# A change to a kernel

A Trainium2 kernel in raw Bass. Each change is traced through the code before it is run; then its result is given, and at the end why.

## The inputs

From the reference program:

~~~python
kernel_name = 'mk_seq_postln_d2_jaxref_r4_633cd6'
~~~

The reference program's inputs, by name, type and shape:

~~~text
L0_attn_x: float32 [4, 1024, 256]
L0_attn_A: float32 [16]
L0_attn_W_b: float32 [16, 256]
L0_attn_b_b: float32 [16]
L0_attn_W_c: float32 [256, 16]
L0_attn_b_c: float32 [256]
L0_attn_D: float32 [256]
L0_attn_W_t: float32 [1, 256]
L0_attn_b_t: float32 [1]
L0_attn_W_o: float32 [256, 256]
L0_attn_b_o: float32 [256]
L0_ffn_Wg: float32 [256, 8]
L0_ffn_W1: float32 [8, 256, 512]
L0_ffn_b1: float32 [8, 512]
L0_ffn_W2: float32 [8, 512, 256]
L0_ffn_b2: float32 [8, 256]
L1_attn_ln_w: float32 [256]
L1_attn_ln_b: float32 [256]
L1_attn_W_qkv: float32 [256, 768]
L1_attn_b_qkv: float32 [768]
L1_attn_W_proj: float32 [256, 256]
L1_attn_b_proj: float32 [256]
L1_ffn_w_gate: float32 [704, 256]
L1_ffn_w_up: float32 [704, 256]
L1_ffn_w_down: float32 [256, 704]
~~~

## The kernel

This version passes the check below. Parts that the changes do not touch are left out, as marked.

~~~python
from contextlib import ExitStack
import numpy as np
import concourse.bass as bass
from concourse import mybir
F32 = mybir.dt.float32
F32R = mybir.dt.float32r
U32 = mybir.dt.uint32
ALU = mybir.AluOpType
ACT = mybir.ActivationFunctionType
AX = mybir.AxisListType
P = 128
B, S, D = 4, 1024, 256
N = 16
TT = S // P
DC = D // P
HALF = 512
NH = S // HALF
E, HID = 8, 512
HC = HID // P
HEADS, DH = 16, 16
NP = HEADS // 2
NB = 4
CH = P // DH
KT = S // P
STACK = 3 * DH
MROWS = STACK + 2
ROW = 64
LEAD = 12
# ... lines 29 to 39 left out
TILES = 2 * B * S // ST + E - 1
# ... lines 41 to 45 left out
class Flow:
    def __init__(self, sem, per):
        self.sem, self.per, self.seen = sem, per, 0
    def inc(self, ins, times=1, by=1):
        ins.then_inc(self.sem, by)
        self.seen += times * by
    def wait(self, eng, b, n, ahead=0):
        eng.wait_ge(self.sem, b * self.per + (ahead * self.per + n))
class Count:
    def __init__(self, sem):
        self.sem, self.seen = sem, 0
    def inc(self, ins, by=1):
        ins.then_inc(self.sem, by)
        self.seen += by
    def wait(self, eng, n):
        eng.wait_ge(self.sem, n)
def transformer(nc, xT, state_cols, WtT, WbT, Wc4, WoT, Dv, bo, sel, Wg, W1, b1, W2, b2, rev,
                lnw_d, lnb_d, Wqkv, bqkv_d, Wproj, bproj, w_gate, w_up, w_down, ident_d, out):
    ctx = ExitStack()
    with ctx:
        def sb(name, shape, dt=F32):
            return ctx.enter_context(nc.sbuf_tensor(name, shape, dt))
        def sem(name):
            return ctx.enter_context(nc.semaphore(name))
# ... lines 70 to 75 left out
        lnw = sb("lnw", [P, DC])
        lnb = sb("lnb", [P, DC])
# ... lines 78 to 84 left out
        X = sb("X", [P, TT, D])
        XT = sb("XT", [P, DC, S])
# ... lines 87 to 90 left out
        ve = sb("ve", [P, 2, TT])
# ... lines 92 to 94 left out
        rstd = sb("rstd", [P, 2, TT])
# ... lines 96 to 100 left out
        nmr = sb("nmr", [P, 2, TT])
# ... lines 102 to 109 left out
        bounds = sb("bounds", [P, S * B // ST])
# ... lines 111 to 118 left out
        full = sb("full", [P, E, S * B // ST])
# ... lines 120 to 138 left out
        Qs = sb("Qs", [P, NB, S], F32R)
        Ks = sb("Ks", [P, NB, S], F32R)
        Qh = sb("Qh", [P, DC, S], F32R)
        Kh = sb("Kh", [P, DC, S], F32R)
        Ql1 = sb("Ql1", [P, S], F32R)
        Kl1 = sb("Kl1", [P, S], F32R)
        V = sb("V", [P, KT, HEADS, 32])
        Pb = sb("Pb", [P, 2, 4, HALF])
        OT = sb("OT", [P, 4, S])
# ... lines 148 to 151 left out
        ones = sb("ones", [2, S])
        rc = sb("rc", [P, 2, HEADS])
        Vf = V[:, :, :, :].rearrange("p k h c -> p (k h c)")
        OTf = OT[:, :, :].rearrange("p g s -> p (g s)")
        Pf = [Pb[:, k, :, :].rearrange("p g n -> p (g n)") for k in range(2)]
        R2 = Vf[:, 0:TT * D].rearrange("p (t d) -> p t d", t=TT)
# ... lines 158 to 160 left out
        xTb = [v[:, 2 * S * k:2 * S * (k + 1)].rearrange("p (c s) -> p c s", c=DC) for v in (OTf, Pbf) for k in range(2)]
        hh_sb = Kl1[:, :].bitcast(F32)
        aa = Vf[:, 3 * S:4 * S]
        bu = Vf[:, S:2 * S]
        Xa = [X[:, :, :], Qhf.rearrange("p (t d) -> p t d", t=TT)]
        W1t = [Pf[k][:, 0:2 * HID].rearrange("p (c n) -> p c n", c=DC) for k in range(2)]
        W2t = [Pf[k][:, 2 * HID:].rearrange("p (c d) -> p c d", d=D) for k in range(2)]
        Xm = [OTf[:, k * SA * D:(k + 1) * SA * D].rearrange("p (a d) -> p a d", a=SA) for k in range(3)]
        XTm = [OTf[:, (3 + k) * DC * ST:(4 + k) * DC * ST].rearrange("p (c n) -> p c n", c=DC) for k in range(1)]
        HTm = [OTf[:, (2 + k) * HC * ST:(3 + k) * HC * ST].rearrange("p (c n) -> p c n", c=HC) for k in range(2)]
        Ym = [Vf[:, S + k * SA * D:S + (k + 1) * SA * D].rearrange("p (a d) -> p a d", a=SA) for k in range(2)]
        b2t = [Vf[:, 2 * S + k * D:2 * S + (k + 1) * D] for k in range(2)]
        XTm.append(Vf[:, 3 * S:3 * S + DC * ST].rearrange("p (c n) -> p c n", c=DC))
        entry = lambda v, n: v.rearrange("p (n w) -> p n w", n=2 * TT)
        lowhot = [entry(v, P) for v in (OTf[:, 0:2 * S], OTf[:, 2 * S:], Vf[:, 0:2 * S], Vf[:, 2 * S:])]
        highhot = [entry(v[:, 0:2 * TT * COLS], COLS) for v in (
            Khf, XT[:, :, :].rearrange("p c s -> p (c s)"), X[:, :, :].rearrange("p t d -> p (t d)"), Qhf)]
# ... lines 178 to 186 stand in the diff
        ON = [Pb[:, k, 0, 0:D] for k in range(2)]
        MT = XT
        XQ = Pf[0]
        XW = Pf[1][:, TT * D // 2:]
        SGb, Hb, qn_h, qm_h, HQ = (OTf[:, k * I:(k + 1) * I] for k in range(5))
        HT = Pf[1][:, 0:IC * P].rearrange("p (c n) -> p c n", c=IC)
        qmx = sb("qmx", [P, TT * D // BLK])
        qsc = sb("qsc", [P, TT * D // BLK])
        qin = sb("qin", [P, TT * D // BLK])
        PS = ctx.enter_context(nc.psum_tensor("PS", [P, 8, HALF], F32))
        def h_dram(name, shape):
            return nc.dram_tensor(name, shape, F32, kind="Internal").ap()
        x_mid = h_dram("x_mid", [B * S, D])
        y_slot = h_dram("y_slot", [TILES * ST, D])
        s_const = sem("s_const")
        s_pro = sem("s_pro")
        s_proA = sem("s_proA")
        s_scan = sem("s_scan")
        s_proT = sem("s_proT")
        s_wq = sem("s_wq")
        s_wld = [sem(f"s_wld{w}") for w in range(3)]
        s_late = sem("s_late")
        s_wqn = sem("s_wqn")
# ... lines 210 to 230 stand in the diff
            "l0", "ve", "rs", "nm", "xn", "lc", "rd", "df", "ee", "mk", "rk", "ah", "lw", "lh", "ix", "py", "mid0", "mid1",
            "tab", "b1", "w1a", "w1b", "w2a", "w2b", "xa", "xb", "xc", "b2a", "b2b", "wgs", "wgc", "gt", "gte", "gw", "hm", "ht", "hte", "hw",
            "tp", "te", "hp", "hr", "yp", "ye", "sta", "stb")}
        spare = {k: sem("s_held_" + k) for k in ("sp", "pool", "act", "dve", "pe")}
        def hold(eng, name):
            eng.sem_inc(spare[name], 1)
        def unit_slot(n):
            return n + max(0, n - 4) // UN
        def turn_slot(p):
            return UN * (p + 1) + 4 + p if p + 1 < NP else SLOTS - 1
        def slot_bank(i):
            return (4, 5, 6, 0, 1, 2)[i % 6] if i < UN else 4 + (i - UN) % 3
# ... lines 243 to 248 stand in the diff
        wc_sb = Vf[:, 128:192].rearrange("p (c n) -> p c n", c=DC)
        wo_sb = Vf[:, 192:192 + 2 * D].rearrange("p (c n) -> p c n", c=DC)
        cols = sb("cols", [P, 7])
        bo_sb = sb("bo_sb", [1, D])
        sel_sb = sb("sel_sb", [1, 32])
        WN = [Khf[0:WP, :].rearrange("p (t k) -> p t k", t=WT),
              XT[:, :, :].rearrange("p c s -> p (c s)")[0:WP, :].rearrange("p (t k) -> p t k", t=WT),
              X[:, :, :].rearrange("p t d -> p (t d)")[:, 0:DC * I].rearrange("p (t k) -> p t k", t=DC)]
        WQ1, WQ2 = Ql1[:, :].bitcast(F32), Kl1[:, :].bitcast(F32)
# ... lines 258 to 270 left out
        def _(sp):
            def load(dst, src, done=s_const):
                sp.dma_start(dst, src).then_inc(done, 16)
# ... lines 274 to 283 left out
            for b in range(B):
                sp.dma_start(xTb[b], xT.rearrange("(c p) s -> p c s", p=P)[:, :, b * S:(b + 1) * S]).then_inc(s_wq, 16)
            load(b1_sb[:, :], b1, s_late)
            load(rev_sb[:, :, :], rev.rearrange("p (t e) -> p t e", t=TT), s_late)
            load(lnw[:, :], lnw_d, s_late)
            load(lnb[:, :], lnb_d, s_late)
# ... lines 290 to 295 left out
            for b in range(B):
                C["xn"].wait(sp, TT * (b + 1))
                C[f"mid{b % 2}"].inc(sp.dma_start(x_mid[b * S:(b + 1) * S, :].rearrange("(t p) d -> p t d", p=P), Xa[b % 2]), by=16)
# ... lines 299 to 337 left out
            for k in range(NB):
                for a in range(2):
                    sp.dma_start(Ks[ROW * a + STACK:ROW * a + MROWS, k, :].bitcast(F32), ones[:, :]).then_inc(s_one, 16)
            with sp.Fori(0, B) as b:
                for p in range(NP):
                    k = p % NB
                    if p == NB:
                        F["qkv"].wait(sp, b, 8)
                    if p >= NB:
                        F["bp"].wait(sp, b, 2 * KT * (p - NB + 1))
                    for dst, high, parts in ((Qs, Qh, (0, 1, 0)), (Ks, Kh, (0, 0, 1))):
                        low = Ql if dst is Qs else Kl
                        if p == 0:
                            F["qkv"].wait(sp, b, 2 if dst is Qs else 4)
                        for a in range(2):
# ... lines 353 to 355 left out
                            for row, part in enumerate(parts):
                                at = ROW * a + row * DH
                                F[f"stk{k}"].inc(sp.dma_start(dst[at:at + DH, k, :].bitcast(F32), lo if part else hi), by=16)
                F["xa"].wait(sp, b, TT - 2 + TT // 2)
                F["xd"].wait(sp, b, 2 + TT // 2)
                hold(sp, "sp")
                F["outd"].inc(sp.dma_start(out.rearrange("(n p) d -> p n d", p=P)[:, bass.ds(b * TT, TT), :],
                                           X[:, :, :]), by=16)
                F["outd"].wait(sp, b, 16)
                sp.sem_inc(F["xfree"].sem, 1)
                F["xfree"].seen += 1
            sp.wait_ge(F["outd"].sem, 16 * B)
        @block.gpsimd
        def _(pool):
# ... lines 370 to 377 left out
            for q in range(2):
                C[f"mid{q}"].wait(pool, 16 * B // 2)
            C["ix"].wait(pool, 2)
            for k in range(TILES):
                if k >= 3:
                    C["tp"].wait(pool, k - 2)
                for a in range(SA):
                    C[("xa", "xb", "xc")[k % 3]].inc(pool.indirect_dma_start(
                        Xm[k % 3][:, a, :], None, x_mid[:, :], bass.IndirectOffsetOnAxis(idx[:, SA * k + a:SA * k + a + 1], 0)), by=16)
# ... lines 387 to 407 stand in the diff
                    F["sld"].wait(pool, b, turn_slot(p) + 1)
                    if p >= NB:
                        F["bp"].wait(pool, b, 2 * KT * (p - NB + 1))
                    hold(pool, "pool")
                    for a in range(2):
                        for hl in range(2):
                            r, at = ROW * a + STACK + hl, (2 * a + hl) * TT
# ... lines 415 to 420 stand in the diff
            act.preload_act_table_set("natural_log_exp_and_others")
            act.wait_ge(s_const, N_CONST)
            C["gt"].wait(act, 1)
            C["gte"].inc(act.activation(XT[:, 0, 0:HALF], PS[:, 4, :], ACT.Copy))
            act.wait_ge(s_proT, 1)
            C["hm"].inc(act.activation(Hm, PS[:, 7, 0:D], ACT.Copy))
            act.wait_ge(s_proT, 2)
            act.wait_ge(s_pro, 2)
            act.activation(aa.rearrange('p (h n) -> p h n', h=NH), PS[:, 0:2, :], ACT.Exp, scale=-1.0, bias=cols[:, 6:7]).then_inc(s_proA, 1)
            act.activation(bu.rearrange('p (h n) -> p h n', h=NH), PS[:, 2:4, :], ACT.Identity, bias=cols[:, 2:3]).then_inc(s_proA, 1)
            C["ht"].wait(act, 1)
            C["hte"].inc(act.activation(XT[:, 1, 0:D], PS[:, 6, 0:D], ACT.Copy))
            C["gw"].wait(act, 1)
            C["gw"].inc(act.activation(Gm[:, :, D:DW], PS[:, 5, E:E + DC * E].rearrange("p (c e) -> p c e", c=DC), ACT.Copy))
            C["hw"].wait(act, 1)
            for b in range(B):
                ins = act.activation(Hz[32 * b:32 * b + 32, b, D:DW], PS[32 * b:32 * b + 32, 5, 4 * E:5 * E], ACT.Copy)
            C["hw"].inc(ins)
            act.wait_ge(s_scan, 1)
            act.activation(aa[:, :], aa[:, :], ACT.Exp, scale=cols[:, 0:1]).then_inc(s_proA, 1)
            def normalise(h):
                b, q = h // 2, h // 2 % 2
                C["ve"].wait(act, h + 1)
                C["rs"].inc(act.activation(lnv[:, 0, 0:4], ve[:, 0, 0:4], ACT.Ln))
                C["rs"].wait(act, 2 * h + 1)
                C["rs"].inc(act.activation(y0[:, 0, 0:4], lnv[:, 0, 0:4], ACT.Exp, scale=-0.5))
                C["nm"].wait(act, h + 1)
                if b >= 2 and h % 2 == 0:
                    C[f"mid{q}"].wait(act, 16 * (b // 2))
                for t in range(4):
                    C["xn"].inc(act.activation(Xa[q][:, 4 * (h % 2) + t, :], PS[:, 4 * (h % 2) + t, 0:D], ACT.Identity,
                                               scale=rsA[:, 4 * (h % 4) + t:4 * (h % 4) + t + 1],
                                               bias=nmA[:, 4 * (h % 4) + t:4 * (h % 4) + t + 1]))
# ... lines 454 to 459 left out
            def x_turned(k):
# ... lines 461 to 463 left out
                C["te"].inc(act.activation(XTm[k % 2], PS[:, 0, :].rearrange("p (c n) -> p c n", c=DC), ACT.Copy))
            x_turned(0)
            C["b1"].wait(act, 1)
            for k in range(TILES):
                if k >= 2:
                    C["yp"].wait(act, SA * (k - 1))
                for hc in range(HC):
                    C["hp"].wait(act, HC * k + hc // 2 * 2 + 2)
                    C["hr"].inc(act.activation(HTm[k % 2][:, hc, :], PS[:, 2 + 2 * (k % 2) + hc // 2, hc % 2 * ST:(hc % 2 + 1) * ST],
                                               ACT.Relu, bias=b1t[:, k, hc:hc + 1]))
                if k + 1 < TILES:
                    x_turned(k + 1)
                if k in w_tile:
                    n = w_tile.index(k)
# ... lines 478 to 492 stand in the diff
                    F["ov"].inc(act.activation(OP[:, p, :], PS[:, 7, :], ACT.Copy))
                def late_norm(i):
                    F["vel"].wait(act, b, i + 1)
                    F["rsl"].inc(act.activation(ll[:, :], vl[:, :], ACT.Ln))
                    F["rsl"].wait(act, b, 2 * i + 1)
                    F["rsl"].inc(act.activation(yl[:, :], ll[:, :], ACT.Exp, scale=-0.5))
                    F["nml"].wait(act, b, i + 1)
# ... lines 500 to 529 stand in the diff
                    for kt in range(KT):
                        for qh in range(2):
                            n = 2 * (KT * p + kt) + qh
                            F["bp"].wait(act, b, n + 1)
                            if n >= 4:
                                F["pv"].wait(act, b, (n - 4) // 2 + 1)
                            F["ex"].inc(act.activation(Pb[:, kt % 2, 2 * qh:2 * qh + 2, :],
                                                       PS[:, 2 * qh:2 * qh + 2, :], ACT.Exp, scale=0.25))
# ... lines 538 to 543 stand in the diff
                        ins = act.activation(MT[:, c, n * P:(n + 1) * P], PS[:, 4 + n % 2, c * P:(c + 1) * P],
                                             ACT.Identity, bias=bqkv[:, 2 * DC + c:2 * DC + c + 1])
                    F["mt"].inc(ins)
                late_norm(0)
                for k in range(2):
                    F["trp"].wait(act, b, 4 + k + 1)
                    w = 2 - k
                    for t in range(2 * k, 2 * k + w):
                        ins = act.activation(XT[:, :, t * P:(t + 1) * P],
                                             PS[:, 4 + k, t % 2 * D:(t % 2 + 1) * D].rearrange("p (c n) -> p c n", c=DC), ACT.Copy)
                    F["xt"].inc(ins)
# ... lines 555 to 562 left out
                for t in range(TT):
                    if t + 1 < TT:
                        silu(t + 1)
                    else:
                        act.preload_act_table_set("natural_log_exp_and_others")
                    F["htp"].wait(act, b, t + 1)
                    if t + 3 < TT:
                        n = t + 3
                        F["xl"].inc(act.activation(XT[:, :, n * P:(n + 1) * P],
                                                   PS[:, 5, D:2 * D].rearrange("p (c n) -> p c n", c=DC), ACT.Copy))
                    if t:
                        F["dp"].wait(act, b, t)
# ... lines 575 to 584 stand in the diff
        @block.tensor
        def _(pe):
            pe.wait_ge(s_const, N_CONST)
            for b in range(B):
                for c in range(DC):
                    pe.matmul(PS[32 * b:32 * b + 32, 7, 0:D], wc_sb[:, c, :], wo_sb[:, c, :], start=(c == 0), stop=False)
                ins = pe.matmul(PS[32 * b:32 * b + 32, 7, 0:D], sel_sb[:, :], bo_sb[:, :], start=False, stop=True)
            ins.then_inc(s_proT, 1)
            pe.wait_ge(s_pro, 6)
            for c in range(DC):
# ... lines 595 to 601 left out
            for m, w in enumerate((wt_sb, wb_sb)):
                for h in range(NH):
                    for c in range(DC):
                        for b in range(B):
                            ins = pe.matmul(PS[32 * b:32 * b + 32, 2 * m + h, :], w[:, c, :],
                                            xTb[b][:, c, h * HALF:(h + 1) * HALF], start=(c == 0), stop=(c == DC - 1),
# ... lines 608 to 626 left out
            def state_out(h):
# ... lines 628 to 630 left out
                for q in range(4):
                    if h >= 2:
                        C["xn"].wait(pe, 4 * (h - 2) + q + 1)
# ... lines 634 to 638 left out
            def warm(n, bank):
                for _ in range(n):
                    ins = pe.matmul(PS[:, bank, :], ident[:, :], wqkv[:, 0, 0:HALF], start=True, stop=True)
            def ranks(g):
                h = 4 + 2 * g
                C["mk"].wait(pe, g + 1)
                C["xn"].wait(pe, 4 * h + 2)
# ... lines 646 to 664 left out
            def x_turn(k):
                pe.wait_ge(C[("xa", "xb", "xc")[k % 3]].sem, 16 * SA * (k // 3 + 1))
# ... lines 667 to 672 left out
            def first_layer(k):
                C["te"].wait(pe, k + 1)
                pe.wait_ge(C["w1a" if k % 2 == 0 else "w1b"].sem, 16 * (k // 2 + 1))
# ... lines 676 to 683 left out
            def second_layer(k):
                C["hr"].wait(pe, HC * (k + 1))
                pe.wait_ge(C["w2a" if k % 2 == 0 else "w2b"].sem, 16 * (k // 2 + 1))
# ... lines 687 to 709 left out
            pe.wait_ge(s_one, 1 + 16 * 2 * NB)
            with pe.Fori(0, B) as b:
                def turn(src, base, wait):
                    for u in range(4):
                        c, th = u // 2, u % 2
                        for q in range(4):
                            t = 4 * th + q
                            if c == 0 and wait is not None:
                                F["zn"].wait(pe, b, wait + t + 1)
                            ins = pe.transpose(PS[:, u, q * P:(q + 1) * P], src[:, t, c * P:(c + 1) * P], ident[:, :])
                        F["trp"].inc(ins)
                turn(ZN, 0, 0)
                F["xt"].wait(pe, b, 4)
                for u in range(8):
                    c, w, th = u // 4, (u % 4) // 2, u % 2
                    if u >= 4:
                        F["qkv"].wait(pe, b, u - 3)
                    for kc in range(DC):
                        if w:
                            tokens = XT[:, kc, th * HALF:(th + 1) * HALF].rearrange("p (i q) -> p i q", q=P)
                        else:
                            tokens = XT[:, kc, :].rearrange("p (i h q) -> p h i q", h=2, q=P)[:, th, :, :]
# ... lines 732 to 735 left out
                def values(t):
                    if t >= 2:
                        F["vv"].wait(pe, b, t - 1)
                    for kc in range(DC):
                        ins = pe.matmul(PS[:, 7 - 4 * (t % 2), 0:D], XT[:, kc, t * P:(t + 1) * P], wqkv[:, kc, 2 * D:3 * D],
                                        start=(kc == 0), stop=(kc == DC - 1))
                    F["vp"].inc(ins)
                def score_max(n):
                    p, r = n // UN, n % UN
                    t, kh, a = r // 4, r % 4 // 2, r % 2
                    if r == 0:
                        F[f"stk{p % NB}"].wait(pe, b, (p // NB + 1) * STK)
# ... lines 748 to 750 left out
                    rows = slice(ROW * a, ROW * a + STACK)
                    F["slp"].inc(pe.matmul(PS[:, slot_bank(i), :], Qs[rows, p % NB, t * P:(t + 1) * P],
                                           Ks[rows, p % NB, kh * HALF:(kh + 1) * HALF], start=True, stop=True))
# ... lines 754 to 760 left out
                def maxima(upto):
                    while issued[0] < min(upto, NP * UN):
# ... lines 763 to 767 left out
                        if issued[0] == NP * UN:
                            turn_max(NP - 1)
                def transposed_scores(p, kt, qh):
# ... lines 771 to 773 left out
                    for a in range(2):
                        rows = slice(ROW * a, ROW * a + MROWS)
                        ins = pe.matmul(PS[:, 2 * qh + a, :], Ks[rows, p % NB, kt * P:(kt + 1) * P],
                                        Qs[rows, p % NB, qh * HALF:(qh + 1) * HALF], start=True, stop=True)
# ... lines 778 to 795 left out
                F["vv"].wait(pe, b, TT)
                F["vm"].wait(pe, b, 1)
                maxima(UN + LEAD)
                for m in range(NP * KT):
# ... lines 800 to 802 left out
                    ahead = UN + LEAD + 4 * m
                    transposed_scores(p, kt, 0)
                    maxima(ahead + 2)
                    transposed_scores(p, kt, 1)
                    maxima(ahead + 3)
                    if m:
                        weigh(m - 1)
                    maxima(ahead + 4)
                weigh(NP * KT - 1)
                F["ov"].wait(pe, b, NP)
                def heads_turn(i):
                    if i >= 2:
                        F["on"].wait(pe, b, 2 * i - 2)
                    for p in range(NP):
# ... lines 817 to 846 left out
                def gate_up(t):
                    if t:
                        F["hh"].wait(pe, b, t)
                    if t >= 3:
                        F["xl"].wait(pe, b, t - 2)
                    else:
                        F["xt"].wait(pe, b, 4 + t // 2 + 1)
                    for w, wT in enumerate((wgT, wuT)):
                        for a in range(2):
                            for c in range(DC):
                                ins = pe.matmul(PS[:, 2 * w + a, 0:IH], XT[:, c, t * P:(t + 1) * P],
# ... lines 858 to 869 left out
                F["trp"].inc(x_tile_turn(1, 4, D))
                gate_up(0)
                F["trp"].inc(x_tile_turn(2, 5, 0))
                for t in range(TT):
# ... lines 874 to 878 left out
                    if t == 0:
                        F["xt"].wait(pe, b, 4 + 2)
                    elif t + 2 < TT:
                        F["xl"].wait(pe, b, t)
# ... lines 883 to 890 left out
        def _(dve):
# ... lines 892 to 915 left out
            dve.sem_inc(s_scan, 1)
# ... lines 917 to 920 left out
            pro(dve.tensor_scalar(bounds[:, :], lane[:, 0:S * B // ST], float(ST), None, ALU.mult))
            pro(dve.tensor_reduce(token[:, 0:1], below[:, :], AX.X, ALU.add))
# ... lines 923 to 929 left out
            dve.sem_inc(s_scan, 1)
            def norm(h):
# ... lines 932 to 938 left out
                C["ve"].inc(dve.tensor_scalar(ve[:, 0, 0:4], mv[:, 0:4, 1], LN_EPS, None, ALU.add))
                C["lc"].inc(dve.tensor_copy(rt[:, 0, 4 * (h % 4):4 * (h % 4) + 4, :], PS[:, 4 * (h % 2):4 * (h % 2) + 4, D:DW]))
                C["rs"].wait(dve, 2 * h + 2)
                r = rsA[:, 4 * (h % 4):4 * (h % 4) + 4]
                pro(dve.tensor_tensor(yt[:, 0, 0:4], y0[:, 0, 0:4], y0[:, 0, 0:4], ALU.mult))
                pro(dve.tensor_tensor(yt[:, 0, 0:4], yt[:, 0, 0:4], ve[:, 0, 0:4], ALU.mult))
                pro(dve.tensor_scalar(yt[:, 0, 0:4], yt[:, 0, 0:4], -0.5, 1.5, ALU.mult, ALU.add))
                pro(dve.tensor_tensor(r, yt[:, 0, 0:4], y0[:, 0, 0:4], ALU.mult))
                C["nm"].inc(dve.scalar_tensor_tensor(nmA[:, 4 * (h % 4):4 * (h % 4) + 4], mv[:, 0:4, 0], -1.0, r, ALU.mult, ALU.mult))
# ... lines 948 to 952 left out
            def choose(g):
                C["lc"].wait(dve, 4 * (g + 1))
                for k in range(2):
                    L = a(0) if k == 0 else a(3)
                    pro(dve.tensor_reduce(one(k), L, AX.X, ALU.max))
                    pro(dve.tensor_tensor(a(1), L, bc(k), ALU.is_equal))
                    pro(dve.tensor_tensor(a(1), a(1), rv, ALU.mult))
                    pro(dve.tensor_reduce(one(2 + k), a(1), AX.X, ALU.max))
# ... lines 961 to 967 left out
            def place(g):
# ... lines 969 to 977 left out
                for k in range(2):
                    pro(dve.tensor_copy(which[:, bb, k, :], one(2 + k).rearrange("p (b t) -> p b t", t=TT)))
                    pro(dve.tensor_reduce(posr[:, bb, k, :], pick[:, k, :, :].rearrange("p (b t) e -> p b t e", t=TT), AX.X, ALU.add))
# ... lines 981 to 983 left out
                if g == 0:
                    dve.sem_inc(C["lw"].sem, 1)
                    C["lw"].seen += 1
# ... lines 987 to 1021 left out
            NB16 = S * B // ST
            pro(dve.tensor_tensor(full[:, :, :], count[:, :].unsqueeze(2).to_broadcast([P, E, NB16]),
                                  bounds[:, :].unsqueeze(1).to_broadcast([P, E, NB16]), ALU.is_gt))
            pro(dve.tensor_reduce(tiles_of[:, :], full[:, :, :], AX.X, ALU.add))
# ... lines 1026 to 1034 left out
            pro(dve.tensor_reduce(flat(which), wide, AX.X, ALU.add))
            pro(dve.tensor_tensor(flat(posr), flat(posr), flat(which), ALU.add))
            pro(dve.tensor_copy(flat(posy), flat(posr)))
            C["py"].seen += 1
            dve.sem_inc(C["py"].sem, 1)
# ... lines 1040 to 1043 left out
            pro(dve.tensor_reduce(tv[:, :], past[:, :, 0:E - 1], AX.X, ALU.add))
            pro(dve.tensor_copy(tab[:, :], tv[0:1, :]))
            dve.sem_inc(C["tab"].sem, 1)
# ... lines 1047 to 1056 left out
            for e in range(E):
                dst = tmp1 if e else b1t
                pro(dve.tensor_tensor(dst[:, :, :], hot[:, :, e].unsqueeze(2).to_broadcast([P, TILES, HC]),
# ... lines 1060 to 1062 left out
            dve.sem_inc(C["b1"].sem, 1)
            def quant(src, parts, n, dst, xn, m):
# ... lines 1065 to 1067 left out
                yield dve.tensor_reduce(qmx[0:parts, 0:nb], v3(src), AX.X, ALU.max, apply_absolute_value=True)
# ... lines 1069 to 1071 left out
                yield dve.tensor_tensor(v3(xn), v3(src), bc(qin), ALU.mult)
                yield dve.tensor_scalar(m.bitcast(U32), xn.bitcast(U32), 0x7FFFFFFF, None, ALU.bitwise_and)
                yield dve.tensor_scalar(m, m, 1.0, STEP, ALU.max, ALU.mult)
                yield dve.tensor_tensor(xn, xn, m, ALU.add)
                yield dve.tensor_tensor(xn, xn, m, ALU.subtract)
                yield dve.tensor_tensor(v3(dst), v3(xn), bc(qsc), ALU.mult)
            def weight_quant():
                for w in range(3):
# ... lines 1080 to 1086 left out
                            yield
                    dve.sem_inc(s_wqn, 1)
            later = weight_quant()
            for k in range(TILES):
                for _ in range(2):
                    next(later, None)
                C["yp"].wait(dve, SA * (k + 1))
                dve.wait_ge(C["b2a" if k % 2 == 0 else "b2b"].sem, 16 * (k // 2 + 1))
                if k >= 2:
                    dve.wait_ge(C["sta" if k % 2 == 0 else "stb"].sem, 16 * (k // 2))
# ... lines 1097 to 1103 stand in the diff
                    ins = dve.bn_stats(st[:, t, :], src[:, t, :])
                link(ins)
                hold(dve, "dve")
                for t in rows:
                    ins = dve.bn_aggr(mv[:, t, :], st[:, t, :])
                link(ins)
            def combine(b, ahead, link, rows):
                F["svc"].wait(dve, b, 1, ahead)
                F["xin"].wait(dve, b, 16, ahead)
                for t in rows:
                    F[f"gat{t // 2}"].wait(dve, b, 64, ahead)
                    hold(dve, "dve")
                    F["y1"].inc(dve.scalar_tensor_tensor(R[:, t, :], Y1[:, t, :], svb[:, 0, t:t + 1], Xin[:, t, :], ALU.mult, ALU.add))
                for t in rows:
                    F["y1"].wait(dve, b, t + 1, ahead)
                    F["y2"].inc(dve.scalar_tensor_tensor(R[:, t, :], Y2[:, t, :], svb[:, 1, t:t + 1], R[:, t, :], ALU.mult, ALU.add))
                F["y2"].wait(dve, b, rows[-1] + 1, ahead)
                hold(dve, "dve")
                row_statistics(R, rows, link)
            def linked(b, flow, count, ahead=0):
                def link(ins):
                    count[0] += 1
# ... lines 1126 to 1134 stand in the diff
                link(dve.tensor_scalar(yt[:, :, :], yt[:, :, :], -0.5, 1.5, ALU.mult, ALU.add))
# ... lines 1136 to 1142 stand in the diff
                steps = [0]
                step = linked(b, "ahead", steps, 1)
                def late_statistics(flow, t):
                    F[flow].wait(dve, b, t + 1)
                    hold(dve, "dve")
                    return dve.bn_stats(stl[:, t, :], R2[:, t, :])
                def late_norm(i, last, own):
                    link(last)
                    hold(dve, "dve")
                    for t in range(TT):
                        ins = dve.bn_aggr(mvl[:, t, :], stl[:, t, :])
                    link(ins)
                    F["vel"].inc(dve.tensor_scalar(vl[:, :], mvl[:, :, 1], LN_EPS, None, ALU.add))
                    F["rsl"].wait(dve, b, 2 * i + 2)
                    if i:
                        F["xa"].wait(dve, b, TT - 2)
                    link(dve.tensor_tensor(tl[:, :], yl[:, :], yl[:, :], ALU.mult))
                    link(dve.tensor_tensor(tl[:, :], tl[:, :], vl[:, :], ALU.mult))
                    link(dve.tensor_scalar(tl[:, :], tl[:, :], -0.5, 1.5, ALU.mult, ALU.add))
                    link(dve.tensor_tensor(rl[:, :], tl[:, :], yl[:, :], ALU.mult))
                    F["nml"].inc(dve.scalar_tensor_tensor(nl[:, :], mvl[:, :, 0], -1.0, rl[:, :], ALU.mult, ALU.mult))
                    for t in range(own):
                        F["xd"].inc(dve.tensor_scalar(X[:, t, :], R2[:, t, :], mvl[:, t, 0:1], rl[:, t:t + 1],
                                                      ALU.subtract, ALU.mult))
                for u in range(8):
                    c, w, th = u // 4, (u % 4) // 2, u % 2
                    F["qka"].wait(dve, b, u + 1)
                    hi, lo = ((Kh, Kl) if w else (Qh, Ql))
                    sl = slice(th * HALF, (th + 1) * HALF)
# ... lines 1172 to 1174 left out
                def row_maxima(lo, hi):
                    for n in range(lo, hi):
# ... lines 1177 to 1180 left out
                        F["sld"].inc(dve.tensor_reduce(MX[:, p % 2, a, t, kh:kh + 1], PS[:, slot_bank(i), :], AX.X, ALU.max))
                def negated_maxima(p):
                    F["sld"].wait(dve, b, unit_slot(UN * (p + 1) - 1) + 1)
                    link(dve.tensor_reduce(NM[:, :, :], MX[:, p % 2, :, :, :], AX.X, ALU.max, negate=True))
                    link(dve.tensor_copy(NMs[:, :, 0, :], NM[:, :, :]))
                    F["nms"].inc(dve.tensor_tensor(NMs[:, :, 1, :], NM[:, :, :], NMs[:, :, 0, :].bitcast(F32), ALU.subtract))
                def maxima_rows(p):
                    i = turn_slot(p)
                    F["slp"].wait(dve, b, i + 1)
                    if p >= 2:
                        F["mrow"].wait(dve, b, 16 * 4 * (p - 1))
                    F["sld"].inc(dve.tensor_copy(MR[:, p % 2, :], PS[0:4 * TT, slot_bank(i), 0:P]))
                row_maxima(0, UN)
                for p in range(NP):
                    negated_maxima(p)
                    if p + 1 < NP:
                        row_maxima(UN * (p + 1), UN * (p + 1) + 4)
                    maxima_rows(p)
                    if p + 1 < NP:
                        row_maxima(UN * (p + 1) + 4, UN * (p + 2))
                F["xn"].wait(dve, b, TT)
                hold(dve, "dve")
# ... lines 1203 to 1208 stand in the diff
                        F["x2"].wait(dve, b, 1)
                    F["rr"].inc(dve.tensor_tensor(R2[:, n, :], PS[:, 6 + n % 2, 0:D], X[:, n, :], ALU.add))
                def ffn_add(t):
                    F["dp"].wait(dve, b, t + 1)
                    F["dr"].inc(dve.tensor_tensor(R2[:, t, :], PS[:, 6 + t % 2, 0:D], X[:, t, :], ALU.add))
                for n in range(TT):
                    i, qh = n // 2, n % 2
                    F["op"].wait(dve, b, i + 1)
                    heads = PS[:, 2 * (i % 2):2 * (i % 2) + 2, :].rearrange("p k (h q c) -> p (k h) q c", q=2, c=32)
                    if n:
                        F["on"].wait(dve, b, n)
                    link(dve.reciprocal(rc[:, qh, :], heads[:, :, qh, DH]))
# ... lines 1221 to 1233 left out
                Xf = X[:, :, :].rearrange("p t d -> p (t d)")
                w = 2 * D
                def quant_x(g):
                    if g:
                        F["xa"].wait(dve, b, 2 * g)
                        F["xq"].wait(dve, b, g)
                    else:
                        F["xd"].wait(dve, b, 2)
                    sl_g = slice(g * w, (g + 1) * w)
                    for q, ins in enumerate(quant(Xf[:, sl_g], P, w, XQ[:, sl_g], XW[:, 0:w], XQ[:, sl_g])):
                        if q < 9:
                            link(ins)
                        else:
                            F["xq"].inc(ins)
                quant_x(0)
                quant_x(1)
                for t in range(TT):
                    F["sg"].wait(dve, b, t + 1)
# ... lines 1252 to 1260 stand in the diff
                        late_statistics("dr", t - 3)
                    for q, ins in enumerate(quant(Hb, P, I, HQ, qn_h, qm_h)):
                        if q < 9:
                            link(ins)
                            if q == 8 and t:
                                F["htp"].wait(dve, b, t)
                        else:
# ... lines 1268 to 1277 stand in the diff
                late_statistics("dr", TT - 2)
                late_norm(1, late_statistics("dr", TT - 1), TT // 2)
                assert links[0] == CHAIN, links
# ... lines 1281 to 1289 stand in the diff
        assert all(f.seen in (f.per, 2 * f.per) for f in F.values())
def kernel(L0_attn_x, L0_attn_A, L0_attn_W_b, L0_attn_b_b, L0_attn_W_c, L0_attn_b_c, L0_attn_D, L0_attn_W_t,
           L0_attn_b_t, L0_attn_W_o, L0_attn_b_o, L0_ffn_Wg, L0_ffn_W1, L0_ffn_b1, L0_ffn_W2, L0_ffn_b2,
           L1_attn_ln_w, L1_attn_ln_b, L1_attn_W_qkv, L1_attn_b_qkv, L1_attn_W_proj, L1_attn_b_proj,
           L1_ffn_w_gate, L1_ffn_w_up, L1_ffn_w_down):
    import concourse.bacc as bacc
    from concourse.bass_utils import run_bass_kernel_spmd
    f = lambda a: np.asarray(a)
    chunks = lambda a: f(a).reshape(-1, P).T
# ... lines 1299 to 1301 left out
    arrays = dict(
        xT=f(L0_attn_x).reshape(B * S, D).T,
# ... lines 1304 to 1331 left out
    out = nc.dram_tensor("out", (B * S, D), F32, kind="ExternalOutput").ap()
    transformer(nc, out=out, **handles)
    r = run_bass_kernel_spmd(nc, [arrays], core_ids=[0])
    return r.results[0]["out"].reshape(B, S, D)
~~~

## The check

Each version is built for the chip and then run in the instruction-level simulator with its race detector on. The run must end, and the outputs must be finite and agree with the reference within bounds. A version can fail by a data race, a semaphore race, a deadlock, NaN or inf, wrong values, a read of memory that it has not written, or a refusal by the build. The simulator fills memory that was never written with NaN and refuses most reads of bytes that still belong to an earlier tile.

## Change 1, to the kernel above

~~~diff
--- before.py
+++ after.py
@@ -178,9 +178,10 @@
         GT = XT[:, 0, 0:HALF].rearrange("p (c o n) -> p c o n", c=DC, o=DC)
         HmT = XT[:, 1, 0:D].rearrange("p (o n) -> p o n", o=DC)
         Hm = XT[:, 1, D:2 * D]
-        Xin = Vf[:, 2 * S:4 * S].rearrange("p (t d) -> p t d", t=TT)
+        XN = Vf[:, 2 * S:4 * S].rearrange("p (t d) -> p t d", t=TT)
+        Xin = XT[:, :, :].rearrange("p c s -> p (c s)").rearrange("p (t d) -> p t d", t=TT)
         Y1, Y2 = (v.rearrange("p (t d) -> p t d", t=TT) for v in (Qhf, Khf))
-        R, ZN = Xin, Y2
+        R, ZN = Y1, Y2
         OP = OTf.rearrange("p (u n) -> p u n", u=NP)
         Ql = [OT[:, 3, :], Ql1[:, :]]
         Kl = [OT[:, 2, :], Kl1[:, :]]
@@ -210,21 +211,22 @@
         s_wtr = sem("s_wtr")
         s_wev = sem("s_wev")
         s_one = sem("s_one")
+        s_room = sem("s_room")
         UN = 2 * TT * 2
         SLOTS = NP * UN + NP
         STK = 16 * 12
         flows = dict(
             **{f"gat{g}": 16 * 4 for g in range(4)}, xin=16, cp=1, svc=1, y1=TT, y2=TT,
-            ve=1, rs=2, nm=1, vel=2, rsl=4, nml=2, zn=TT, xn=TT, xa=TT - 2 + TT // 2, xd=2 + TT // 2, x2=1, vm=1, trp=4 + 2, xt=4 + 2, xl=TT - 3,
+            ve=1, rs=2, nm=1, vel=2, rsl=4, nml=2, zn=TT, xn=1, xw=TT, xa=TT - 2 + TT // 2, xd=2 + TT // 2, x2=1, vm=1, trp=4 + 2, xt=4 + 2, xl=TT - 3,
             qkp=8, qka=8, qkv=8, vp=TT, vv=TT, **{f"stk{k}": NP // NB * STK for k in range(NB)}, mrow=16 * 4 * NP,
             slp=SLOTS, sld=SLOTS, nms=NP,
             bp=2 * KT * NP, ex=2 * KT * NP, pv=KT * NP, ov=NP,
             op=TT // 2, on=TT, mp=TT, mt=TT, pr=TT, rr=TT,
             xq=TT // 2, gup=TT, sg=TT, hh=TT, hq=TT, htp=TT, htv=TT, dp=TT, dr=TT,
-            outd=16, xfree=1, qsf=1, ahead=0, chain=0,
+            outd=16, xfree=1, ahead=0, chain=0,
         )
         F = {k: Flow(sem("f_" + k), v) for k, v in flows.items()}
-        CHAIN, AHEAD = 144, 17
+        CHAIN, AHEAD = 144, 13
         F["ahead"].per = AHEAD
         F["chain"].per = CHAIN
         C = {k: Count(sem("c_" + k)) for k in (
@@ -243,6 +245,7 @@
         def slot_free(i):
             before = [k for k in range(max(0, i - 8), i) if slot_bank(k) == slot_bank(i)]
             return before[-1] + 1 if before else 0
+        halves = (range(0, TT // 2), range(TT // 2, TT))
         block = ctx.enter_context(nc.Block())
         wt_sb = Vf[:, 0:64].rearrange("p (c n) -> p c n", c=DC)
         wb_sb = Vf[:, 64:128].rearrange("p (c n) -> p c n", c=DC)
@@ -387,21 +390,23 @@
             C["sta"].wait(pool, 16 * ((TILES + 1) // 2))
             C["stb"].wait(pool, 16 * (TILES // 2))
             C["py"].wait(pool, 1)
-            with pool.Fori(0, B) as b:
-                F["qsf"].wait(pool, b, 1)
-                hold(pool, "pool")
+            def fetch(b):
                 F["xin"].inc(pool.dma_start(
                     Xin, x_mid.rearrange("(n p) d -> p n d", p=P)[:, bass.ds(b * TT, TT), :]), by=16)
                 F["cp"].inc(pool.tensor_copy(posb[:, :, :], posy[:, bass.ds(b, 1), :, :].rearrange("p o k t -> p (o k) t")))
-                F["cp"].wait(pool, b, 1)
-                hold(pool, "pool")
                 F["svc"].inc(pool.tensor_copy(svb[:, :, :], sv[:, bass.ds(b, 1), :, :].rearrange("p o k t -> p (o k) t")))
-                for g in range(TT // 2):
+            def gathers(groups):
+                for g in groups:
                     for t in (2 * g, 2 * g + 1):
                         for k, dst in enumerate((Y1, Y2)):
                             F[f"gat{g}"].inc(pool.indirect_dma_start(
                                 dst[:, t, :], None, y_slot[:, :], bass.IndirectOffsetOnAxis(posb[:, k, t:t + 1], 0)), by=16)
-                F["xn"].wait(pool, b, TT)
+            def sequence(b, more):
+                F["xfree"].wait(pool, b, 1)
+                F["xw"].wait(pool, b, TT)
+                hold(pool, "pool")
+                F["xn"].inc(pool.tensor_copy(X[:, :, :], XN))
+                F["xn"].wait(pool, b, 1)
                 hold(pool, "pool")
                 F["vm"].inc(pool.memset(V[:, :, :, DH:32], 1.0))
                 for p in range(NP):
@@ -415,6 +420,23 @@
                             F["mrow"].inc(pool.dma_start(
                                 Qs[r:r + 1, p % NB, :].rearrange("o (t q) -> o t q", t=TT).bitcast(F32),
                                 MR[at:at + TT, p % 2, :].bitcast(F32)), by=16)
+                    if more and p == 5:
+                        F["vv"].wait(pool, b, TT)
+                        F[f"stk{NB - 1}"].wait(pool, b, NP // NB * STK)
+                        hold(pool, "pool")
+                        fetch(b + 1)
+                        F["cp"].wait(pool, b, 1, 1)
+                        hold(pool, "pool")
+                        gathers((0, 1))
+                    if more and p == 6:
+                        gathers((2, 3))
+            pool.wait_ge(s_room, 1)
+            fetch(0)
+            F["cp"].wait(pool, 0, 1)
+            gathers(range(TT // 2))
+            with pool.Fori(0, B - 1) as b:
+                sequence(b, True)
+            sequence(B - 1, False)
             pool.wait_ge(s_one, 1 + 16 * 2 * NB)
         @block.scalar
         def _(act):
@@ -478,15 +500,25 @@
                     _, dst, rows, width = turns[n]
                     act.wait_ge(s_wtr, n + 1)
                     act.activation(dst, PS[0:rows, 1, 0:width], ACT.Copy).then_inc(s_wev, 1)
-            def ahead_norm(b, ahead):
+            def ahead_root(b, ahead):
                 F["ve"].wait(act, b, 1, ahead)
                 F["rs"].inc(act.activation(lnv[:, :, :], ve[:, :, :], ACT.Ln))
                 F["rs"].wait(act, b, 1, ahead)
                 F["rs"].inc(act.activation(y0[:, :, :], lnv[:, :, :], ACT.Exp, scale=-0.5))
+            def next_rows(b, ahead, rows):
                 F["nm"].wait(act, b, 1, ahead)
                 hold(act, "act")
-                for t in range(TT):
+                for t in rows:
                     F["zn"].inc(act.activation(ZN[:, t, :], R[:, t, :], ACT.Identity, scale=rstd[:, 1, t:t + 1], bias=nmr[:, 1, t:t + 1]))
+            def next_residual(rows):
+                for t in rows:
+                    F["xw"].inc(act.activation(XN[:, t, :], R[:, t, :], ACT.Identity, scale=rstd[:, 0, t:t + 1], bias=nmr[:, 0, t:t + 1]))
+            def turned(b, ahead):
+                for u in range(4):
+                    c, th = u // 2, u % 2
+                    F["trp"].wait(act, b, u + 1, ahead)
+                    F["xt"].inc(act.activation(XT[:, c, th * HALF:(th + 1) * HALF], PS[:, u, :], ACT.Identity,
+                                               scale=lnw[:, c:c + 1], bias=lnb[:, c:c + 1]))
             def sequence(b, more):
                 def evac_o(p):
                     F["pv"].wait(act, b, KT * (p + 1))
@@ -500,30 +532,18 @@
                     hold(act, "act")
                     for t in range(TT // 2 if i else 2, TT):
                         F["xa"].inc(act.activation(X[:, t, :], R2[:, t, :], ACT.Identity, scale=rl[:, t:t + 1], bias=nl[:, t:t + 1]))
-                def turned(base, scale=None):
-                    for u in range(4):
-                        c, th = u // 2, u % 2
-                        F["trp"].wait(act, b, base + u + 1)
-                        dst = XT[:, c, th * HALF:(th + 1) * HALF]
-                        if scale is None:
-                            ins = act.activation(dst, PS[:, u, :], ACT.Copy)
-                        else:
-                            ins = act.activation(dst, PS[:, u, :], ACT.Identity, scale=lnw[:, c:c + 1],
-                                                 bias=lnb[:, c:c + 1])
-                        F["xt"].inc(ins)
-                turned(0, scale=True)
+                F["xw"].wait(act, b, TT)
                 for u in range(8):
                     F["qkp"].wait(act, b, u + 1)
                     c, w, th = u // 4, (u % 4) // 2, u % 2
                     dst = (Kh if w else Qh)[:, c, th * HALF:(th + 1) * HALF]
                     F["qka"].inc(act.activation(dst, PS[:, u % 4, :], ACT.Identity,
                                                 bias=bqkv[:, w * DC + c:w * DC + c + 1]))
-                F["xfree"].wait(act, b, 1)
-                hold(act, "act")
-                for t in range(TT):
-                    F["xn"].inc(act.activation(X[:, t, :], R[:, t, :], ACT.Identity, scale=rstd[:, 0, t:t + 1], bias=nmr[:, 0, t:t + 1]))
                 for t in range(TT):
                     F["vp"].wait(act, b, t + 1)
+                    if t == TT // 2:
+                        F["xn"].wait(act, b, 1)
+                        hold(act, "act")
                     F["vv"].inc(act.activation(V[:, t, :, 0:DH], PS[:, 7 - 4 * (t % 2), 0:D].rearrange("p (h d) -> p h d", d=DH),
                                                ACT.Copy))
                 for p in range(NP):
@@ -538,6 +558,8 @@
                         if kt == 0 and p > 0:
                             evac_o(p - 1)
                 evac_o(NP - 1)
+                if more:
+                    ahead_root(b, 1)
                 for n in range(TT):
                     F["mp"].wait(act, b, n + 1)
                     for c in range(DC):
@@ -575,10 +597,16 @@
                     act.activation(HT[:, 0:4, :], PS[:, 4, :].rearrange("p (c n) -> p c n", c=4), ACT.Copy)
                     act.activation(HT[:, 4, :], PS[:, 5, 0:P], ACT.Copy)
                     F["htv"].inc(act.activation(HT[0:I - 5 * P, 5, :], PS[0:I - 5 * P, 5, P:2 * P], ACT.Copy))
+                    if more and t in (3, 4):
+                        next_rows(b, 1, halves[t - 3])
+                    if more and t in (5, 6):
+                        next_residual(halves[t - 5])
                 if more:
-                    ahead_norm(b, 1)
+                    turned(b, 1)
                 late_norm(1)
-            ahead_norm(0, 0)
+            ahead_root(0, 0)
+            next_rows(0, 0, range(TT))
+            turned(0, 0)
             with act.Fori(0, B - 1) as b:
                 sequence(b, True)
             sequence(B - 1, False)
@@ -1097,7 +1125,7 @@
                 C["ye"].inc(dve.tensor_tensor(Ym[k % 2], PS[:, 6 + k % 2, :].rearrange("p (a d) -> p a d", a=SA),
                                               b2t[k % 2].unsqueeze(1).to_broadcast([P, SA, D]), ALU.add))
             dve.wait_ge(s_wev, len(turns))
-            dve.sem_inc(F["qsf"].sem, 1)
+            dve.sem_inc(s_room, 1)
             dve.sem_inc(F["xfree"].sem, 1)
             def row_statistics(src, rows, link):
                 for t in rows:
@@ -1126,9 +1154,10 @@
                     F[flow].inc(ins)
                     F[flow].wait(dve, b, count[0], ahead)
                 return link
-            def ahead_norm(b, ahead, link):
+            def ahead_variance(link):
                 link(dve.tensor_scalar(ve[:, 1, :], mv[:, :, 1], 1.0 + LN_EPS, LN_EPS * LN_EPS, ALU.mult, ALU.add))
                 F["ve"].inc(dve.tensor_scalar(ve[:, 0, :], mv[:, :, 1], LN_EPS, None, ALU.add))
+            def ahead_norm(b, ahead, link):
                 F["rs"].wait(dve, b, 2, ahead)
                 link(dve.tensor_tensor(yt[:, :, :], y0[:, :, :], y0[:, :, :], ALU.mult))
                 link(dve.tensor_tensor(yt[:, :, :], yt[:, :, :], ve[:, :, :], ALU.mult))
@@ -1136,7 +1165,6 @@
                 link(dve.tensor_tensor(rstd[:, :, :], yt[:, :, :], y0[:, :, :], ALU.mult))
                 F["nm"].inc(dve.scalar_tensor_tensor(nmr[:, :, :], mv[:, :, 0].unsqueeze(1).to_broadcast([P, 2, TT]), -1.0,
                                                      rstd[:, :, :], ALU.mult, ALU.mult))
-            halves = (range(0, TT // 2), range(TT // 2, TT))
             def sequence(b, more):
                 links = [0]
                 link = linked(b, "chain", links)
@@ -1203,6 +1231,10 @@
                 for t in range(TT):
                     ins = dve.scalar_tensor_tensor(X[:, t, :], X[:, t, :], 2.0, bproj_sb[:, :], ALU.mult, ALU.add)
                 F["x2"].inc(ins)
+                if more:
+                    for g in range(TT // 2):
+                        combine(b, 1, step, (2 * g, 2 * g + 1))
+                    ahead_variance(step)
                 def proj_add(n):
                     F["pr"].wait(dve, b, n + 1)
                     if n == 0:
@@ -1252,9 +1284,6 @@
                     F["hh"].inc(dve.tensor_tensor(Hb.rearrange("p (a n) -> p a n", a=2), PS[:, 2:4, 0:IH],
                                                   SGb.rearrange("p (a n) -> p a n", a=2), ALU.mult))
                     F["hh"].wait(dve, b, t + 1)
-                    if t == 1 and more:
-                        dve.sem_inc(F["qsf"].sem, 1)
-                        F["qsf"].seen += 1
                     if t >= 2:
                         ffn_add(t - 2)
                     if t >= 3:
@@ -1268,10 +1297,8 @@
                             F["hq"].inc(ins)
                     if t in (0, 2):
                         quant_x(2 + t // 2)
-                    if more and t >= 2:
-                        combine(b, 1, step, ((0, 1), (2,), (3,), (4,), (5,), (6, 7))[t - 2])
-                if more:
-                    ahead_norm(b, 1, step)
+                    if more and t == 2:
+                        ahead_norm(b, 1, step)
                 ffn_add(TT - 2)
                 late_statistics("dr", TT - 3)
                 ffn_add(TT - 1)
@@ -1281,9 +1308,13 @@
                 assert not more or steps[0] == AHEAD, steps
             first = [0]
             step = linked(0, "ahead", first)
-            for rows in ((0, 1), (2,), (3,), (4,), (5,), (6, 7)):
-                combine(0, 0, step, rows)
+            for g in range(TT // 2):
+                combine(0, 0, step, (2 * g, 2 * g + 1))
+            ahead_variance(step)
             ahead_norm(0, 0, step)
+            F["nm"].wait(dve, 0, 1)
+            for t in range(TT):
+                F["xw"].inc(dve.tensor_scalar(XN[:, t, :], R[:, t, :], rstd[:, 0, t:t + 1], nmr[:, 0, t:t + 1], ALU.mult, ALU.add))
             with dve.Fori(0, B - 1) as b:
                 sequence(b, True)
             sequence(B - 1, False)
~~~

### Trace

1. Hunks in order.
 - Aliases: XN takes Vf[2S:4S], Xin moves to XT, R moves to Y1 (Qh bytes); ZN stays on Y2 (Kh bytes).
 - Semaphores: `s_room` is new and `qsf` goes. `xn` changes from TT to 1, `xw=TT` is new, and AHEAD goes from 17 to 13.
 - `halves` moves up.
 - Pool: `fetch`, `gathers` and `sequence`, with X copied from XN and the prefetch placed at p == 5 and 6.
 - Activation: `ahead_root`, `next_rows`, `next_residual` and `turned(b, ahead)`. The X writes that incremented `xn` are removed, and `next_rows` and `next_residual` go into the FFN loop.
 - Vector: `s_room` is incremented, `ahead_variance` is split off, and combine runs after `x2`. `ahead_norm` runs at t == 2, and a first XN is written before the loop.

2. Build counts. One `row_statistics` call links twice, so four combines give 8. `ahead_variance` links once and `ahead_norm` four times: 8 + 1 + 4 = 13 = AHEAD, and the steps assert holds. The old sum, 6*2 + 1 + 4 = 17, confirms the rule. The chain calls are unaltered, so 144 stands.
 For `f.seen in (f.per, 2 * f.per)`:
 - `xt`: 4 + (2 + 4) + 2 = 12 = 2*6.
 - `zn` and `xw`: 8 + 8.
 - `xn`: two traces of the pool's `sequence`, one increment each, 2 = 2*1.
 - `gat`: 2*64.
 - `xin`: 32.
 Nothing here stops the build. `pool.tensor_copy(X[:, :, :], XN)` moves SBUF to SBUF, which GpSimd may do.

3. Start-up. Does the first fetch overwrite prologue data in XT? `pool.wait_ge(s_room, 1)` is met by `dve.sem_inc(s_room, 1)`, which follows `dve.wait_ge(s_wev, len(turns))`, the evacuations of the turned weights. The gathers into Qh and Kh follow `F["cp"].wait(pool, 0, 1)`. Combine waits `svc`, `xin` at 16 and each `gat` at 64, so every byte it reads has landed; 64 is the full count of four DMAs, as the Trainium skill's DMA page requires. R[:, t] overwrites Y1[:, t] element by element, and `y1` is awaited before the second pass. Closed.

4. First XN. Vector writes XN only after `F["nm"].wait(dve, 0, 1)`. Activation writes ZN after `nm`, when Y2's last reader (`y2`, awaited) is done. `turned(0, 0)` writes XT after `trp`, hence after combine read Xin. Activation's `F["xw"].wait(act, b, TT)` precedes the Qh evacuations, so R is not overwritten while XN is still being made from it. At trip 0 that value is 8, from Vector; Activation adds its own increments later, in the FFN. Two engines feed `xw`, but that wait orders them.

5. XN against V. V[:, 4] starts at float 2048 = 2S, the first float of XN. Activation reaches t == 4 with `F["xn"].wait(act, b, 1)`, after the copy is complete; the pool's own memset of V waits for the same count. Tiles 0 to 3 lie below XN. Closed.

6. Prefetch at p == 5. Could a gather into Qh or Kh overtake a stack DMA still reading it? The pool waits stk3 at its full count, which covers p = 3 and 7. For p = 6, `turn_slot(5) + 1` = 32*6 + 4 + 5 + 1 = 202 slots must be reduced by Vector. That includes the first units of pair 6, whose matmuls waited for stk2's full count. XT is free after `vv` reaches TT. Later, MT overwrites Xin only after `mp`, which depends on `on`, which Vector increments after combine. No race found.

7. Who still waits on `xn`? The pool now increments it with `F["xn"].inc(pool.tensor_copy(X[:, :, :], XN))`, once per sequence and by 1. The Activation loop that gave eight per sequence is deleted. The waits in the diff are converted: pool with 1, Activation with 1. Vector has one too, just above the `x2` loop: `F["xn"].wait(dve, b, TT)` then `hold(dve, "dve")`. The listing prints these as lines 1201 and 1202, immediately before "lines 1203 to 1208 stand in the diff". The hunk `@@ -1203,6 +1231,10 @@` begins after them. The diff has no hunk between `-1136,7 +1165,6` and `-1203,6 +1231,10`, so nothing between them was altered. That wait survives with argument TT = 8.

8. Its value. `wait` does `eng.wait_ge(self.sem, b * self.per + (ahead * self.per + n))`. With per = 1 the targets are 8, 9, 10 and 11 for b = 0 to 3. The semaphore reaches 1 in sequence 0 and could reach at most 4 in the whole run. Could an unseen line raise it? The `seen` assert caps the increments counted in `seen` at 2, which the two pool traces already supply; a bare `sem_inc` on it in a left-out line is unlikely.

9. Can the pool run ahead and lift the count within trip 0? Its second `sequence` starts with `F["xfree"].wait(pool, 1, 1)` and `F["xw"].wait(pool, 1, 8)` (target 16). Those need SP's output of sequence 0 and Activation's `next_residual`, both downstream of Vector passing line 1201. So `xn` stays at 1 and Vector stops in trip 0 after its row maxima. Without Vector neither `x2`, combine nor `on` arrives; the tensor engine, Activation and SP then stall behind it, on every schedule.

10. Weighing. Steps 2 to 6 close on their waits. Step 7's stale count is certain and comes in the first sequence, before any output is stored. The forecast is a hang: Vector waits for `xn` >= 8 while it stands at 1.

Verdict before the run: it deadlocks (chance of passing: 3 in 100).

### Result

The version deadlocked.

~~~text
DeadlockException: Deadlock detected!
simulate(): machine quiescent with 38 timeline(s) still parked — deadlock:
  core 0 I-10187: parked on SemWait { wait: SyncWait { sync_type: semaphore, id: 131, ant_name: Some("f_xn"), wait_mode: sem_ge_reg, wait_value: None, wait_reg: Some("DVE_tmp_10184") }, receive_overhead_ns: 11 }
  core 0 I-12271: parked on SemWait { wait: SyncWait { sync_type: semaphore, id: 133, ant_name: Some("f_xa"), wait_mode: sem_ge_reg, wait_value: None, wait_reg: Some("SP_tmp_1200") }, receive_overhead_ns: 0 }
  core 0 I-12275: parked on SemWait { wait: SyncWait { sync_type: semaphore, id: 173, ant_name: Some("f_xfree"), wait_mode: sem_ge_reg, wait_value: None, wait_reg: Some("Pool_tmp_1593") }, receive_overhead_ns: 8 }
  core 0 I-3286: parked on SemWait { wait: SyncWait { sync_type: semaphore, id: 124, ant_name: Some("f_ve"), wait_mode: sem_ge_reg, wait_value: None, wait_reg: Some("Activation_tmp_3283") }, receive_overhead_ns: 8 }
  core 0 I-7749: parked on SemWait { wait: SyncWait { sync_type: semaphore, id: 158, ant_name: Some("f_on"), wait_mode: sem_ge_reg, wait_value: None, wait_reg: Some("PE_tmp_5586") }, receive_overhead_ns: 29 }
[cut]
~~~

## Trying a fix

Step 7 found the fault and step 8 gives its arithmetic. I-10187 waits on `f_xn` through `DVE_tmp_10184`, Vector's `F["xn"].wait(dve, b, TT)` with target 8 against 1. The parked `f_ve`, `f_on`, `f_xa` and `f_xfree` waits are its dependants in the printed part of the cut message.

~~~diff
--- before.py
+++ after.py
@@ -1227,5 +1227,5 @@
                     if p + 1 < NP:
                         row_maxima(UN * (p + 1) + 4, UN * (p + 2))
-                F["xn"].wait(dve, b, TT)
+                F["xn"].wait(dve, b, 1)
                 hold(dve, "dve")
                 for t in range(TT):
~~~

The target becomes b + 1, which the pool's single copy of XN into X supplies in each sequence, so Vector touches X only after that copy is complete. The Pool and Activation waits already use 1, and no traced increment or chain count changes. The new risk is what the stall hid: the prefetch into XT, Qh and Kh and the work placed in the FFN loop now run for the first time. Their printed waits appear to close, but left-out lines keep some doubt. Chance of passing: 86 in 100.

The patched version passed the check.

The pass confirms that Vector's wait for `xn` was the only fault the check could see. The patch cures it and gives up no overlap or part of the change; no other printed wait on `f_xn` needs mending. The forecast's "now run for the first time" is false of the prefetch: Pool had already issued it in sequence 0 of the deadlocked run. The patched version was not run on a chip.

## Why change 1 failed

The deciding rule, from `Flow.wait` and the increments: a wait's target must be reachable by the increments ahead of it. Before the change, eight Activation increments and per = TT kept this wait satisfiable. A chip (not run) would hang too; the Trainium skill's page on debugging hangs lists unsatisfiable semaphore waits as a cause.

The trace in hindsight. The forecast was right. Step 7 decided it by finding the unconverted Vector wait, and step 8 put the number on it. Step 9 showed that Pool cannot lift the count, and the message bears this out.

Steps 7, 8 and 9 hold. Recounted: AHEAD 4 * 2 + 1 + 4 = 13, `turn_slot(5) + 1` = 202, `xw` target 16, V tile 4 at float 2048.

The unprinted `on` increments and `mp` matmuls carry part of steps 6 and 9. Pool was parked on its second `xfree` wait, so the first sequence's prefetch at p == 5 and 6 was issued in the deadlocked run. That run stopped before Vector's `x2`. For the last part of step 6, MT over Xin, and for the later sequences, the evidence in simulation is the pass of the patched version.

To carry over. When a change alters how many increments a semaphore receives, or the count per sequence from which its targets are computed, recompute the target of every remaining wait on it, including waits in lines the diff does not touch.
